# A change to a kernel

A Trainium2 kernel in raw Bass. Each change is traced through the code before it is run; then its result is given, and at the end why.

## The inputs

From the reference program:

~~~python
kernel_name = 'mk_cond_resid_d2_seqx_r2_8f828c'
~~~

The reference program's inputs, by name, type and shape:

~~~text
x: float32 [128, 128, 512]
cond_1024: float32 [128, 512]
mask_Bx1x1xS_ff0: float32 [128, 1, 1, 128]
L0_cond_c_attn_w: float32 [512, 1536]
L0_cond_c_attn_b: float32 [1536]
L0_cond_c_proj_w: float32 [512, 512]
L0_cond_c_proj_b: float32 [512]
L0_cond_uk_w: float32 [512, 512]
L0_cond_uk_b: float32 [512]
L0_cond_uv_w: float32 [512, 512]
L0_cond_uv_b: float32 [512]
L1_cond_weight: float32 [1, 512, 512, 1]
~~~

## The kernel

This version passes the check below.

~~~python
from contextlib import ExitStack
import concourse.bass as bass
from concourse import mybir
ALU = mybir.AluOpType
ACT = mybir.ActivationFunctionType
F32 = mybir.dt.float32
F32R = mybir.dt.float32r
P = 128
NB = 128
PAIRS = NB // 2
E = 512
NC = E // P
HD = 32
HC = P // HD
H = E // HD
KEYS = P + 1
IMG = P
KPAD = KEYS + 1
MASK_OUT = -10000.0
LOWEST = -3.4e38
QSCALE = float(HD) ** -0.5
WSCALE = float(E) ** -0.5
EPS = 1e-8
class Pair:
    def __init__(self, k):
        self.k = k
    def at(self, d):
        return Pair(self.k + d)
    @property
    def slot(self):
        return self.k % 2
    def count(self, per, n):
        return self.k * per + n
    def dma(self, n=1):
        return (self.k // 2 + n) * 16
    def batch(self):
        return 2 * self.k
def build(nc, x, xt, cond, mask, wqkv, bqkv, wproj, bproj, uk_w, uk_b, uv_w, uv_b, l1w, out):
    x_v = x.rearrange("b s e -> s b e")
    out_v = out.rearrange("b s e -> s b e")
    vrow_dram = nc.dram_tensor("v_rows", [NB, E], F32, kind="Internal").ap()
    pblocks = [nc.dram_tensor(f"p_blocks{b}", [HC, HD, HC, H * HD], F32, kind="Internal").ap() for b in range(2)]
    with ExitStack() as ctx:
        def sb(name, shape, dt=F32):
            return ctx.enter_context(nc.sbuf_tensor(name, shape, dt))
        def sem(name):
            return ctx.enter_context(nc.semaphore(name))
        w_hi = sb("w_hi", [P, NC, 3 * E], F32R)
        w_lo = sb("w_lo", [P, NC, 3 * E], F32R)
        wp_hi = sb("wp_hi", [P, NC, E], F32R)
        wp_lo = sb("wp_lo", [P, NC, E], F32R)
        l_hi = sb("l_hi", [P, NC, NC, P], F32R)
        l_lo = sb("l_lo", [P, NC, NC, P], F32R)
        ident0 = sb("ident0", [P, P])
        ident = sb("ident", [P, P])
        qbias = sb("qbias", [P, NC])
        kbias = sb("kbias", [P, NC])
        ukbias = sb("ukbias", [P, NC])
        uvbias = sb("uvbias", [P, NC])
        pbias = sb("pbias", [P, E])
        kimgT = sb("kimgT", [P, NB, NC])
        vimgT = sb("vimgT", [P, NB, NC])
        ysc = sb("ysc", [P, NB, NC])
        dnorm = sb("dnorm", [P, NB, NC])
        vrow = sb("vrow", [P, 2, E])
        xin = sb("xin", [P, 2, E])
        xT = sb("xT", [P, NC, 2, P])
        xb = sb("xb", [P, 2, 2, E])
        xT_hi = sb("xT_hi", [P, 2, NC, 2, P], F32R)
        xT_lo = sb("xT_lo", [P, 2, NC, 2, P], F32R)
        k_hi = sb("k_hi", [P, NC, 2, KPAD], F32R)
        k_lo = sb("k_lo", [P, NC, 2, KPAD], F32R)
        cond_st = sb("cond_st", [P, 2, E])
        v = sb("v", [P, 2, 2, E])
        S = [sb(f"S{b}", [P, H, KEYS]) for b in range(2)]
        pB = [sb(f"pB{b}", [P, 4, H, HD]) for b in range(2)]
        pT = [sb(f"pT{b}", [P, 4, H, HD]) for b in range(2)]
        aT_hi = sb("aT_hi", [P, 2, NC, P], F32R)
        aT_lo = sb("aT_lo", [P, 2, NC, P], F32R)
        yx = sb("yx", [P, NC, 2, P])
        yx_hi = sb("yx_hi", [P, NC, 2, P], F32R)
        yx_lo = sb("yx_lo", [P, NC, 2, P], F32R)
        maskb = sb("maskb", [P, 2, 2, KEYS])
        nmax = sb("nmax", [P, 2, H])
        pmax = sb("pmax", [P, 2, H])
        zsum = sb("zsum", [P, 2, H])
        rz = sb("rz", [P, 2, H])
        q_hi, q_lo = (t[:].rearrange("p b c q -> p (b c q)").rearrange("p (c b q) -> p c b q", c=NC, b=2)
                      for t in (aT_hi, aT_lo))
        qc_hi, qc_lo = (t[:].rearrange("p b c q -> p (b c q)").rearrange("p (c q) -> p c q", c=NC)
                        for t in (aT_hi, aT_lo))
        att = ctx.enter_context(nc.psum_tensor("att", [P, 4, 512], F32))
        A = ctx.enter_context(nc.psum_tensor("A", [P, 2, 512], F32))
        B = ctx.enter_context(nc.psum_tensor("B", [P, 2, 512], F32))
        def rows_of(ap):
            return ap.rearrange("p (o i) -> p o i", o=NC)
        flat_S = [s[:].rearrange("p h k -> p (h k)") for s in S]
        flat_xb = xb[:].rearrange("p a b e -> p (a b e)")
        flat_pB = [t[:].rearrange("p j h q -> p (j h q)") for t in pB]
        stages = flat_S[0], flat_S[1], flat_xb, flat_pB[0]
        w_stage = [ap[:, 0:3 * E] for ap in stages]
        uk_nat = rows_of(flat_pB[1])
        uv_nat = [ap[:, 3 * E:4 * E] for ap in stages]
        wp_stage = flat_xb
        l_nat = [flat_S[d // 3][:, E * (d % 3):E * (d % 3) + E] for d in range(NC)]
        w_sq = flat_pB[1].rearrange("p (c d s) -> p c d s", c=NC, d=NC)
        uT = [v[:, 0, 0, :], v[:, 0, 1, :], v[:, 1, 0, :], v[:, 1, 1, :]]
        cond_nat, condT = cond_st[:, 0], cond_st[:, 1].rearrange("p (c b) -> p c b", c=NC)
        yx_flat = yx[:].rearrange("p c b t -> p (c b t)")
        uvb_bc, ysq = yx_flat[:, 0:E], yx_flat[:, E:2 * E].rearrange("p (c b) -> p c b", c=NC)
        vb_bc, vrow_st = vrow[:, 1, :], vrow[:, 0, :]
        dn_u, dn_r, dn_t = (ap.rearrange("p (d b) -> p d b", d=NC) for ap in (uvb_bc, cond_st[:, 0], cond_st[:, 1]))
        w_loaded = [sem(f"w_loaded{n}") for n in range(NC)]
        cond_loaded, uk_loaded, uv_loaded = sem("cond_loaded"), sem("uk_loaded"), sem("uv_loaded")
        l_loaded, wp_loaded, bias_loaded = sem("l_loaded"), sem("wp_loaded"), sem("bias_loaded")
        ident_ready, mask_zero, k_zero = sem("ident_ready"), sem("mask_zero"), sem("k_zero")
        w_hi_done, w_lo_done = sem("w_hi_done"), sem("w_lo_done")
        unit_done = sem("unit_done")
        unit_kept = sem("unit_kept")
        l_lo_done = sem("l_lo_done")
        vrow_ready, vrow_stored = sem("vrow_ready"), sem("vrow_stored")
        dn_step, dn_root = sem("dn_step"), sem("dn_root")
        x_loaded, xt_loaded = sem("x_loaded"), sem("xt_loaded")
        mask_loaded = [sem(f"mask_loaded{n}") for n in range(2)]
        stored = [sem(f"stored{n}") for n in range(2)]
        vrow_loaded = sem("vrow_loaded")
        xhi_done = sem("xhi_done")
        xlo_done = sem("xlo_done")
        k_done, q_done, v_done = sem("k_done"), sem("q_done"), sem("v_done")
        khi_done, qhi_done, v_kept = sem("khi_done"), sem("qhi_done"), sem("v_kept")
        s_done, s_kept = sem("s_done"), sem("s_kept")
        sel_done = sem("sel_done")
        klo_done, qlo_done = sem("klo_done"), sem("qlo_done")
        rowmax_done, max_done = sem("rowmax_done"), sem("max_done")
        exp_done = sem("exp_done")
        rz_done = sem("rz_done")
        norm_done = sem("norm_done")
        blocks_done = sem("blocks_done")
        p_sent = [sem(f"p_sent{b}") for b in range(2)]
        p_placed = [sem(f"p_placed{b}") for b in range(2)]
        av_done = sem("av_done")
        ahi_done, alo_done = sem("ahi_done"), sem("alo_done")
        proj_done = sem("proj_done")
        xb_done = sem("xb_done")
        x1_done = sem("x1_done")
        yx_done = sem("yx_done")
        yhi_done, ylo_done = sem("yhi_done"), sem("ylo_done")
        l1_done = sem("l1_done")
        out_done = sem("out_done")
        block = ctx.enter_context(nc.Block())
        def columns(unit, c):
            return unit[:, c // 2, 256 * (c % 2):256 * (c % 2) + 256]
        def run_pairs(step):
            for k in range(PAIRS):
                step(Pair(k), k > 0, k < PAIRS - 1)
        LAST = Pair(PAIRS - 1)
        COND, Y, UK, KIMG, UV, VIMG, VROW, L1, DN = 0, 1, 2, 6, 7, 11, 12, 13, 17
        def bank(u):
            return att[:, u % 4, :]
        def chunked(u):
            return bank(u).rearrange("p (c n) -> p c n", c=NC)
        @block.sync
        def _(sp):
            def load_x(p):
                sp.dma_start(xin[:], x_v[:, bass.ds(p.batch(), 2), :]).then_inc(x_loaded, 16)
            def load_xt(p):
                sp.dma_start(xT[:].rearrange("p c b t -> p (c b t)"), xt[p.k]).then_inc(xt_loaded, 16)
            def load_mask(p):
                rows = mask[bass.ds(p.batch(), 2), 0, 0, :].partition_broadcast(P)
                sp.dma_start(maskb[:, p.slot, :, 0:P], rows).then_inc(mask_loaded[p.slot], 16)
            def load_vrow(p):
                rows = vrow_dram[bass.ds(p.batch(), 2), :].partition_broadcast(P)
                sp.dma_start(vrow[:], rows).then_inc(vrow_loaded, 16)
            w_v = wqkv.rearrange("(c p) n -> p c n", p=P)
            sp.dma_start(cond_nat, cond).then_inc(cond_loaded, 16)
            load_xt(Pair(0))
            sp.dma_start(uk_nat, uk_w.rearrange("(o p) i -> p o i", p=P)).then_inc(uk_loaded, 16)
            for c in range(NC):
                sp.dma_start(w_stage[c], w_v[:, c, :]).then_inc(w_loaded[c], 16)
                if c == 0:
                    for dst, src in ((qbias, bqkv[0:E]), (kbias, bqkv[E:2 * E]), (ukbias, uk_b), (uvbias, uv_b)):
                        sp.dma_start(dst[:], src.rearrange("(c p) -> p c", p=P),
                                     allow_slow_non_contiguous=True).then_inc(bias_loaded, 16)
                    for dst, src in ((pbias[:], bproj), (vb_bc, bqkv[2 * E:3 * E]), (uvb_bc, uv_b)):
                        sp.dma_start(dst, src.partition_broadcast(P)).then_inc(bias_loaded, 16)
            for o in range(NC):
                sp.dma_start(uv_nat[o], uv_w[P * o:P * o + P, :]).then_inc(uv_loaded, 16)
            sp.wait_ge(w_hi_done, 2)
            sp.wait_ge(w_lo_done, 2)
            l_v = l1w[0, :, :, 0].rearrange("(s d) i -> d s i", d=NC)
            for d in range(NC):
                sp.dma_start(l_nat[d], l_v[d]).then_inc(l_loaded, 16)
            sp.wait_ge(w_hi_done, 3)
            sp.wait_ge(w_lo_done, 3)
            sp.wait_ge(unit_done, UV + NC)
            sp.dma_start(rows_of(wp_stage), wproj.rearrange("(c p) n -> p c n", p=P)).then_inc(wp_loaded, 16)
            sp.wait_ge(mask_zero, 1)
            load_mask(Pair(0))
            sp.wait_ge(vrow_ready, 2)
            sp.dma_start(vrow_dram, vrow_st).then_inc(vrow_stored, 16)
            load_x(Pair(0))
            sp.wait_ge(xlo_done, 1)
            load_xt(Pair(1))
            sp.wait_ge(vrow_stored, 16)
            load_vrow(Pair(0))
            def place_p(p, b):
                sp.wait_ge(blocks_done, p.count(2, b + 1))
                if p.k:
                    sp.wait_ge(av_done, p.at(-1).count(2, b + 1))
                    sp.wait_ge(p_placed[b], p.count(16, 0))
                for i in range(HC):
                    sp.dma_start(pblocks[b][:, :, i, :].rearrange("j a f -> a j f"),
                                 pB[b][HD * i:HD * i + HD].rearrange("p j h q -> p j (h q)")).then_inc(p_sent[b], 16)
            def take_p(p, b):
                sp.wait_ge(p_sent[b], p.count(64, 64))
                sp.dma_start(pT[b][:].rearrange("p i h q -> p i (h q)"),
                             pblocks[b].rearrange("j a i f -> (j a) i f")).then_inc(p_placed[b], 16)
            def store(q):
                sp.wait_ge(out_done, q.count(2, 2))
                sp.dma_start(out_v[:, bass.ds(q.batch(), 2), :], xb[:, q.slot]).then_inc(stored[q.slot], 16)
            def step(p, back, ahead):
                if p.k > 1:
                    store(p.at(-2))
                if ahead:
                    if back:
                        sp.wait_ge(max_done, p.at(-1).count(2, 2))
                    load_mask(p.at(1))
                    sp.wait_ge(v_kept, p.count(2, 2))
                    load_vrow(p.at(1))
                if p.k + 2 < PAIRS:
                    sp.wait_ge(xlo_done, p.at(1).count(1, 1))
                    load_xt(p.at(2))
                place_p(p, 0)
                take_p(p, 0)
                place_p(p, 1)
                if ahead:
                    sp.wait_ge(xb_done, p.count(1, 1))
                    load_x(p.at(1))
                take_p(p, 1)
            run_pairs(step)
            store(LAST.at(-1))
            store(LAST)
            for n in range(2):
                sp.wait_ge(stored[n], 16 * (PAIRS // 2))
        @block.gpsimd
        def _(pool):
            nc.gpsimd.memset(ident0[:], 0.0).then_inc(ident_ready, 1)
            pool.wait_ge(ident_ready, 1)
            nc.gpsimd.affine_select(out=ident[:], in_=ident0[:], compare_op=ALU.not_equal, fill=1.0, base=0,
                                    pattern=[[-1, P]], channel_multiplier=1).then_inc(ident_ready, 1)
            nc.gpsimd.memset(maskb[:, :, :, IMG:KEYS], 0.0).then_inc(mask_zero, 1)
            for t in (k_hi, k_lo):
                nc.gpsimd.memset(t[:, :, :, KEYS:KPAD].bitcast(F32), 0.0).then_inc(k_zero, 1)
            mask_out = pool.to_reg(MASK_OUT)
            def scale_y(q, b):
                pool.wait_ge(x1_done, q.count(2, b + 1))
                nc.gpsimd.tensor_tensor(
                    yx[:, :, b, :], xb[:, q.slot, b].rearrange("p (c l) -> p c l", c=NC),
                    ysc[:, q.batch() + b, :].unsqueeze(2).to_broadcast([P, NC, P]),
                    ALU.mult).then_inc(yx_done, 1)
            def normalize(p, b, chunks):
                pool.wait_ge(rz_done, p.count(2, b + 1))
                for c in chunks:
                    heads = slice(HC * c, HC * c + HC)
                    s = S[b][:, heads, 0:P]
                    nc.gpsimd.tensor_tensor(s, s, rz[:, b, heads].unsqueeze(2).to_broadcast([P, HC, P]),
                                            ALU.mult).then_inc(norm_done, 1)
            def add_bias(p):
                pool.wait_ge(x_loaded, p.count(16, 16))
                if p.k == 0:
                    pool.wait_ge(bias_loaded, 16 * 7)
                    pool.wait_ge(w_hi_done, NC + 1)
                    pool.wait_ge(w_lo_done, NC + 1)
                if p.k > 1:
                    pool.wait_ge(stored[p.slot], p.at(-2).dma())
                nc.gpsimd.tensor_tensor(xb[:, p.slot], xin[:],
                                        pbias[:].unsqueeze(1).to_broadcast([P, 2, E]), ALU.add).then_inc(xb_done, 1)
            def step(p, back, ahead):
                for b in range(2):
                    for g in range(2):
                        pool.wait_ge(s_kept, p.count(4, 2 * b + g + 1))
                        s = S[b][:, 8 * g:8 * g + 8, 0:P]
                        nc.gpsimd.affine_select(out=s, in_=s, compare_op=ALU.is_ge, fill=mask_out, base=0,
                                                pattern=[[0, 8], [-1, P]], channel_multiplier=1)\
                            .then_inc(sel_done, 1)
                normalize(p, 0, range(NC))
                if back:
                    scale_y(p.at(-1), 0)
                normalize(p, 1, range(0, 1))
                if back:
                    scale_y(p.at(-1), 1)
                normalize(p, 1, range(1, NC))
                add_bias(p)
            run_pairs(step)
            scale_y(LAST, 0)
            scale_y(LAST, 1)
        @block.scalar
        def _(act):
            def keep_xT_hi(p):
                act.wait_ge(xt_loaded, p.count(16, 16))
                if p.k > 1:
                    act.wait_ge(v_done, p.at(-2).count(2, 2))
                nc.scalar.activation(xT_hi[:, p.slot], xT[:], ACT.Copy).then_inc(xhi_done, 1)
            def keep_q_hi(p):
                for c in range(NC):
                    if c % 2 == 0:
                        act.wait_ge(q_done, p.count(2, c // 2 + 1))
                    last = nc.scalar.activation(qc_hi[:, c, :], columns(B, c), ACT.Identity, bias=qbias[:, c:c + 1])
                    if c % 2:
                        last.then_inc(qhi_done, 1)
            def keep_k_hi(p):
                act.wait_ge(k_done, p.count(1, 1))
                for c in range(NC):
                    nc.scalar.activation(k_hi[:, c, :, 0:P],
                                         columns(A, c).rearrange("p (b t) -> p b t", b=2), ACT.Identity,
                                         bias=kbias[:, c:c + 1])
                nc.scalar.activation(k_hi[:, :, :, IMG].rearrange("p c b -> p b c"),
                                     kimgT[:, bass.ds(p.batch(), 2), :], ACT.Copy).then_inc(khi_done, 1)
            def exps(p, b, heads):
                if heads[0] == 0:
                    act.wait_ge(max_done, p.count(2, b + 1))
                for h in heads:
                    last = nc.scalar.activation(S[b][:, h, :], S[b][:, h, :], ACT.Exp, bias=nmax[:, b, h:h + 1],
                                                accum_out=zsum[:, b, h:h + 1])
                if h == H - 1:
                    last.then_inc(exp_done, 1)
            def keep_yx_hi(q, b):
                act.wait_ge(yx_done, q.count(2, b + 1))
                nc.scalar.activation(yx_hi[:, :, b], yx[:, :, b], ACT.Copy).then_inc(yhi_done, 1)
            def keep_unit(u, out_ap, in_ap):
                act.wait_ge(unit_done, u + 1)
                return nc.scalar.activation(out_ap, in_ap, ACT.Copy)
            def keep_image(u, dst, bias):
                act.wait_ge(unit_done, u + 1)
                for c in range(NC):
                    last = nc.scalar.activation(dst[:, :, c], bank(u)[:, P * c:P * c + P], ACT.Identity,
                                                bias=bias[:, c:c + 1])
                last.then_inc(unit_kept, 1)
            def keep_w_hi(c):
                act.wait_ge(w_loaded[c], 16)
                nc.scalar.activation(w_hi[:, c, :], w_stage[c], ACT.Copy).then_inc(w_hi_done, 1)
            keep_unit(COND, condT, chunked(COND)).then_inc(unit_kept, 1)
            keep_unit(Y, ysc[:].rearrange("p b c -> p c b"), chunked(Y))
            nc.scalar.activation(ysq, chunked(Y), ACT.Square).then_inc(unit_kept, 1)
            keep_xT_hi(Pair(0))
            for n in range(NC):
                keep_unit(UK + n, uT[n], bank(UK + n)).then_inc(unit_kept, 1)
            keep_w_hi(0)
            keep_w_hi(1)
            act.wait_ge(bias_loaded, 16 * 7)
            keep_image(KIMG, kimgT, ukbias)
            keep_w_hi(2)
            keep_w_hi(3)
            act.wait_ge(unit_kept, KIMG + 1)
            keep_k_hi(Pair(0))
            for n in range(NC):
                keep_unit(UV + n, uT[n], bank(UV + n)).then_inc(unit_kept, 1)
            keep_q_hi(Pair(0))
            keep_image(VIMG, vimgT, uvbias)
            act.wait_ge(w_lo_done, NC)
            for c in range(NC):
                keep_unit(L1 + c, l_hi[:, c].rearrange("p d s -> p (d s)"), bank(L1 + c))
                nc.scalar.activation(w_sq[:, c].rearrange("p d s -> p (d s)"), bank(L1 + c),
                                     ACT.Square).then_inc(unit_kept, 1)
            act.wait_ge(wp_loaded, 16)
            nc.scalar.activation(wp_hi[:].rearrange("p c n -> p (c n)"), wp_stage, ACT.Copy).then_inc(w_hi_done, 1)
            def step(p, back, ahead):
                if ahead:
                    keep_xT_hi(p.at(1))
                for n in range(4):
                    act.wait_ge(s_done, p.count(4, n + 1))
                    if back and n % 2 == 0:
                        act.wait_ge(blocks_done, p.at(-1).count(2, n // 2 + 1))
                    heads = slice(8 * (n % 2), 8 * (n % 2) + 8)
                    scores = att[:, :, 0:2 * KPAD].rearrange("p j (c k) -> p j c k", c=2)
                    nc.scalar.activation(S[n // 2][:, heads, :].rearrange("p (c j) k -> p j c k", c=2),
                                         scores[:, :, :, 0:KEYS], ACT.Copy, scale=QSCALE).then_inc(s_kept, 1)
                exps(p, 0, range(0, 12))
                if back:
                    keep_aT_hi(p.at(-1), 0)
                exps(p, 0, range(12, H))
                if back:
                    keep_aT_hi(p.at(-1), 1)
                exps(p, 1, range(H))
                if back:
                    keep_yx_hi(p.at(-1), 0)
                if ahead:
                    keep_k_hi(p.at(1))
                if back:
                    keep_yx_hi(p.at(-1), 1)
                if not back:
                    act.wait_ge(dn_step, 1)
                    nc.scalar.activation(dn_r, dn_u, ACT.Sqrt).then_inc(dn_root, 1)
                if ahead:
                    keep_q_hi(p.at(1))
            def keep_aT_hi(p, b):
                act.wait_ge(av_done, p.count(2, b + 1))
                for c in range(NC):
                    last = nc.scalar.activation(aT_hi[:, b, c, :], att[:, b, P * c:P * c + P], ACT.Identity,
                                                bias=vimgT[:, p.batch() + b, c:c + 1])
                last.then_inc(ahi_done, 1)
            run_pairs(step)
            keep_aT_hi(LAST, 0)
            keep_aT_hi(LAST, 1)
            keep_yx_hi(LAST, 0)
            keep_yx_hi(LAST, 1)
        @block.vector
        def _(dve):
            def splits_low(out_ap, in_ap, hi_ap):
                return nc.vector.tensor_tensor(out_ap, in_ap, hi_ap.bitcast(F32), ALU.subtract)
            def keep_xT_lo(p):
                dve.wait_ge(xhi_done, p.count(1, 1))
                splits_low(xT_lo[:, p.slot], xT[:], xT_hi[:, p.slot]).then_inc(xlo_done, 1)
            def keep_k_lo(p):
                dve.wait_ge(khi_done, p.count(1, 1))
                for c in range(NC):
                    nc.vector.scalar_tensor_tensor(
                        out=k_lo[:, c, :, 0:P], in0=columns(A, c).rearrange("p (b t) -> p b t", b=2),
                        scalar=kbias[:, c:c + 1], in1=k_hi[:, c, :, 0:P].bitcast(F32), op0=ALU.add, op1=ALU.subtract)
                nc.vector.tensor_tensor(
                    k_lo[:, :, :, IMG].rearrange("p c b -> p b c"),
                    kimgT[:, bass.ds(p.batch(), 2), :], k_hi[:, :, :, IMG].bitcast(F32).rearrange("p c b -> p b c"),
                    ALU.subtract).then_inc(klo_done, 1)
            def keep_q_lo(p, half):
                dve.wait_ge(qhi_done, p.count(2, half + 1))
                for c in range(2 * half, 2 * half + 2):
                    last = nc.vector.scalar_tensor_tensor(
                        out=qc_lo[:, c, :], in0=columns(B, c), scalar=qbias[:, c:c + 1],
                        in1=qc_hi[:, c, :].bitcast(F32), op0=ALU.add, op1=ALU.subtract)
                last.then_inc(qlo_done, 1)
            def keep_v(p, b):
                dve.wait_ge(vrow_loaded, p.count(16, 16))
                dve.wait_ge(v_done, p.count(2, b + 1))
                nc.vector.tensor_tensor(v[:, p.slot, b, :], B[:, b, :], vrow[:, b, :], ALU.add).then_inc(v_kept, 1)
            def row_max(p, b, g):
                dve.wait_ge(mask_loaded[p.slot], p.dma())
                dve.wait_ge(sel_done, p.count(4, 2 * b + g + 1))
                for h in range(8 * g, 8 * g + 8):
                    last = nc.vector.tensor_tensor_reduce(
                        out=S[b][:, h, :], in0=S[b][:, h, :], in1=maskb[:, p.slot, b, :], scale=1.0, scalar=LOWEST,
                        op0=ALU.add, op1=ALU.max, accum_out=pmax[:, b, h:h + 1])
                if g == 0:
                    return
                last.then_inc(rowmax_done, 1)
                dve.wait_ge(rowmax_done, p.count(2, b + 1))
                nc.vector.tensor_scalar(nmax[:, b, :], pmax[:, b, :], -1.0, None, ALU.mult).then_inc(max_done, 1)
            def invert_sum(p, b):
                dve.wait_ge(exp_done, p.count(2, b + 1))
                nc.vector.reciprocal(rz[:, b, :], zsum[:, b, :]).then_inc(rz_done, 1)
            def transpose_blocks(p, b):
                dve.wait_ge(norm_done, p.count(8, 4 * b + 4))
                if p.k:
                    dve.wait_ge(p_sent[b], p.count(64, 0))
                nc.vector.transpose(pB[b][:].rearrange("p j h q -> p h j q"), S[b][:, :, 0:P]).then_inc(blocks_done, 1)
            def first_residual(q, b):
                if b == 0:
                    dve.wait_ge(xb_done, q.count(1, 1))
                dve.wait_ge(proj_done, q.count(2, b + 1))
                nc.vector.tensor_tensor(xb[:, q.slot, b], B[:, b, :], xb[:, q.slot, b], ALU.add).then_inc(x1_done, 1)
            def keep_yx_lo(q, b):
                dve.wait_ge(yhi_done, q.count(2, b + 1))
                splits_low(yx_lo[:, :, b], yx[:, :, b], yx_hi[:, :, b]).then_inc(ylo_done, 1)
            def demodulate(q, unit):
                for a in range(2):
                    dve.wait_ge(l1_done, q.count(2, a + 1))
                    for d in range(2 * a, 2 * a + 2):
                        for b in range(2):
                            x1 = xb[:, q.slot, b, P * d:P * d + P]
                            last = nc.vector.scalar_tensor_tensor(
                                out=x1, in0=columns(unit, d)[:, P * b:P * b + P],
                                scalar=dnorm[:, q.batch() + b, d:d + 1], in1=x1, op0=ALU.mult, op1=ALU.add)
                    last.then_inc(out_done, 1)
            def keep_aT_lo(p, b):
                dve.wait_ge(ahi_done, p.count(2, b + 1))
                for c in range(NC):
                    last = nc.vector.scalar_tensor_tensor(
                        out=aT_lo[:, b, c, :], in0=att[:, b, P * c:P * c + P],
                        scalar=vimgT[:, p.batch() + b, c:c + 1], in1=aT_hi[:, b, c, :].bitcast(F32),
                        op0=ALU.add, op1=ALU.subtract)
                last.then_inc(alo_done, 1)
            keep_xT_lo(Pair(0))
            for c in range(NC):
                dve.wait_ge(w_hi_done, c + 1)
                splits_low(w_lo[:, c, :], w_stage[c], w_hi[:, c, :]).then_inc(w_lo_done, 1)
            dve.wait_ge(bias_loaded, 16 * 7)
            nc.vector.tensor_tensor(vb_bc, vb_bc, uvb_bc, ALU.subtract).then_inc(vrow_ready, 1)
            keep_k_lo(Pair(0))
            keep_q_lo(Pair(0), 0)
            keep_q_lo(Pair(0), 1)
            dve.wait_ge(unit_done, VROW + 1)
            dve.wait_ge(vrow_ready, 1)
            nc.vector.tensor_tensor(vrow_st, vb_bc, bank(VROW), ALU.subtract).then_inc(vrow_ready, 1)
            for c in range(NC):
                dve.wait_ge(unit_kept, L1 + c)
                splits_low(l_lo[:, c].rearrange("p d s -> p (d s)"), bank(L1 + c),
                           l_hi[:, c].rearrange("p d s -> p (d s)")).then_inc(l_lo_done, 1)
            dve.wait_ge(w_hi_done, NC + 1)
            splits_low(wp_lo[:].rearrange("p c n -> p (c n)"), wp_stage,
                       wp_hi[:].rearrange("p c n -> p (c n)")).then_inc(w_lo_done, 1)
            def take_demod_sum():
                dve.wait_ge(unit_done, DN + 1)
                nc.vector.tensor_scalar(dn_u, chunked(DN), WSCALE * WSCALE, EPS, ALU.mult, ALU.add)\
                    .then_inc(dn_step, 1)
            def invert_demod_root():
                dve.wait_ge(dn_root, 1)
                nc.vector.reciprocal(dn_t, dn_r).then_inc(dn_step, 1)
                dve.wait_ge(dn_step, 2)
                nc.vector.tensor_tensor(dn_r, dn_t, dn_t, ALU.mult).then_inc(dn_step, 1)
                dve.wait_ge(dn_step, 3)
                nc.vector.tensor_tensor(dn_r, dn_r, dn_u, ALU.mult).then_inc(dn_step, 1)
                dve.wait_ge(dn_step, 4)
                nc.vector.tensor_scalar(dn_r, dn_r, -0.5, 1.5, ALU.mult, ALU.add).then_inc(dn_step, 1)
                dve.wait_ge(dn_step, 5)
                nc.vector.scalar_tensor_tensor(out=dnorm[:].rearrange("p b d -> p d b"), in0=dn_t, scalar=WSCALE,
                                               in1=dn_r, op0=ALU.mult, op1=ALU.mult).then_inc(dn_step, 1)
                dve.wait_ge(dn_step, 6)
            def step(p, back, ahead):
                if ahead:
                    keep_xT_lo(p.at(1))
                row_max(p, 0, 0)
                row_max(p, 0, 1)
                row_max(p, 1, 0)
                row_max(p, 1, 1)
                keep_v(p, 0)
                if not back:
                    keep_v(p, 1)
                    take_demod_sum()
                if back:
                    keep_aT_lo(p.at(-1), 0)
                invert_sum(p, 0)
                if back:
                    keep_aT_lo(p.at(-1), 1)
                    keep_v(p, 1)
                    first_residual(p.at(-1), 0)
                transpose_blocks(p, 0)
                if back:
                    first_residual(p.at(-1), 1)
                invert_sum(p, 1)
                if back:
                    keep_yx_lo(p.at(-1), 0)
                if ahead:
                    keep_k_lo(p.at(1))
                if back:
                    keep_yx_lo(p.at(-1), 1)
                if not back:
                    invert_demod_root()
                if ahead:
                    keep_q_lo(p.at(1), 0)
                if back:
                    transpose_blocks(p, 1)
                if ahead:
                    keep_q_lo(p.at(1), 1)
                if not back:
                    transpose_blocks(p, 1)
                if back:
                    demodulate(p.at(-1), A)
            run_pairs(step)
            keep_aT_lo(LAST, 0)
            keep_aT_lo(LAST, 1)
            first_residual(LAST, 0)
            first_residual(LAST, 1)
            keep_yx_lo(LAST, 0)
            keep_yx_lo(LAST, 1)
            demodulate(LAST, A)
        @block.tensor
        def _(pe):
            def transpose(out_ap, in_ap):
                return nc.tensor.transpose(out_ap, in_ap, ident[:])
            def three_products(out_ap, lhs_rhs_pairs):
                n = len(lhs_rhs_pairs)
                for i, ((l_h, l_l), (r_h, r_l)) in enumerate(lhs_rhs_pairs):
                    nc.tensor.matmul(out_ap, l_h, r_h, start=(i == 0), stop=False)
                    nc.tensor.matmul(out_ap, l_h, r_l, start=False, stop=False)
                    last = nc.tensor.matmul(out_ap, l_l, r_h, start=False, stop=(i == n - 1))
                return last
            def x_moving(p, n):
                return tuple(t[:, p.slot, n].rearrange("p b t -> p (b t)") for t in (xT_hi, xT_lo))
            def project_k(p, half):
                pe.wait_ge(xlo_done, p.count(1, 1))
                if p.k > 0:
                    pe.wait_ge(klo_done, p.at(-1).count(1, 1))
                if p.k > 2:
                    pe.wait_ge(out_done, p.at(-3).count(2, 2))
                for c in range(2 * half, 2 * half + 2):
                    w = slice(E + P * c, E + P * c + P)
                    last = three_products(columns(A, c), [((w_hi[:, n, w], w_lo[:, n, w]), x_moving(p, n))
                                                          for n in range(NC)])
                if half:
                    last.then_inc(k_done, 1)
            def project_q(p, back):
                for c in range(NC):
                    if p.k > 1 and c % 2 == 0:
                        pe.wait_ge(x1_done, p.at(-2).count(2, c // 2 + 1))
                    w = slice(P * c, P * c + P)
                    last = three_products(columns(B, c), [((w_hi[:, n, w], w_lo[:, n, w]), x_moving(p, n))
                                                          for n in range(NC)])
                    if c % 2:
                        last.then_inc(q_done, 1)
            def project_v(p):
                for b in range(2):
                    pe.wait_ge(qlo_done, p.count(2, b + 1))
                    for n in range(NC):
                        x_h, x_l, w_h, w_l = xT_hi[:, p.slot, n, b, :], xT_lo[:, p.slot, n, b, :], w_hi[:, n, 2 * E:], w_lo[:, n, 2 * E:]
                        for m, (left, right) in enumerate(((x_h, w_h), (x_h, w_l), (x_l, w_h))):
                            last = nc.tensor.matmul(B[:, b, :], left, right, start=(n == m == 0),
                                                    stop=(n == NC - 1 and m == 2))
                            if n == NC - 1 and m == 2:
                                last.then_inc(v_done, 1)
                            yield
            def scores_and_v(p, back):
                v_steps = project_v(p)
                if not back:
                    for _ in range(3 * NC):
                        next(v_steps)
                    pe.wait_ge(unit_kept, L1 + NC - 1)
                    pe.wait_ge(l_lo_done, NC)
                pe.wait_ge(qlo_done, p.count(2, 2))
                pe.wait_ge(klo_done, p.count(1, 1))
                if not back:
                    pe.wait_ge(k_zero, 2)
                if p.k > 1:
                    pe.wait_ge(alo_done, p.at(-2).count(2, 2))
                for n in range(4):
                    b = n // 2
                    if n:
                        pe.wait_ge(s_kept, p.count(4, n))
                    for half in range(2):
                        c = 2 * (n % 2) + half
                        to = slice(KPAD * half, KPAD * half + KPAD)
                        for m, (q, k) in enumerate(((q_hi, k_hi), (q_hi, k_lo), (q_lo, k_hi))):
                            for j in range(HC):
                                rows = slice(HD * j, HD * j + HD)
                                last = nc.tensor.matmul(att[:, j, to], q[rows, c, b, :], k[rows, c, b, :],
                                                        start=(m == 0), stop=(m == 2))
                    last.then_inc(s_done, 1)
                    for _ in range(6):
                        next(v_steps, None)
            def attend(p, b):
                pe.wait_ge(p_placed[b], p.count(16, 16))
                for h in range(H):
                    c, j = h // HC, h % HC
                    last = nc.tensor.matmul(att[HD * j:HD * j + HD, b, P * c:P * c + P],
                                            v[:, p.slot, b, HD * h:HD * h + HD], pT[b][:, :, h, :],
                                            start=True, stop=True)
                last.then_inc(av_done, 1)
            def project_out(q, b):
                pe.wait_ge(alo_done, q.count(2, b + 1))
                last = three_products(B[:, b, :], [((aT_hi[:, b, n, :], aT_lo[:, b, n, :]),
                                                    (wp_hi[:, n, :], wp_lo[:, n, :])) for n in range(NC)])
                last.then_inc(proj_done, 1)
            def modulated(q, unit):
                pe.wait_ge(ylo_done, q.count(2, 2))
                for d in range(NC):
                    last = three_products(columns(unit, d), [
                        ((l_hi[:, c, d, :], l_lo[:, c, d, :]),
                         (yx_hi[:, c].rearrange("p b l -> p (b l)"), yx_lo[:, c].rearrange("p b l -> p (b l)")))
                        for c in range(NC)])
                    if d % 2:
                        last.then_inc(l1_done, 1)
            def transposes(u, blocks):
                for n, block_ap in enumerate(blocks):
                    last = transpose(bank(u)[:, P * n:P * n + P], block_ap)
                last.then_inc(unit_done, 1)
            def image(u):
                for o in range(NC):
                    for n in range(NC):
                        last = nc.tensor.matmul(bank(u)[:, P * o:P * o + P], uT[n][:, P * o:P * o + P],
                                                condT[:, n, :], start=(n == 0), stop=(n == NC - 1))
                last.then_inc(unit_done, 1)
            pe.wait_ge(ident_ready, 2)
            pe.wait_ge(cond_loaded, 16)
            transposes(COND, [cond_nat[:, P * c:P * c + P] for c in range(NC)])
            by_chunk = cond_nat.rearrange("p (s c) -> p c s", c=NC)
            transposes(Y, [by_chunk[:, c, :] for c in range(NC)])
            pe.wait_ge(uk_loaded, 16)
            for n in range(NC):
                if n >= 2:
                    pe.wait_ge(unit_kept, n - 1)
                transposes(UK + n, [uk_nat[:, o, P * n:P * n + P] for o in range(NC)])
            pe.wait_ge(unit_kept, UK + NC)
            image(KIMG)
            pe.wait_ge(w_lo_done, NC)
            for half in range(2):
                project_k(Pair(0), half)
            pe.wait_ge(uv_loaded, 16 * NC)
            pe.wait_ge(unit_kept, KIMG + 1)
            for n in range(NC):
                transposes(UV + n, [uv_nat[o][:, P * n:P * n + P] for o in range(NC)])
            project_q(Pair(0), 0)
            pe.wait_ge(unit_kept, UV + NC)
            image(VIMG)
            for n in range(NC):
                last = nc.tensor.matmul(bank(VROW), condT[:, n, :], uT[n], start=(n == 0), stop=(n == NC - 1))
            last.then_inc(unit_done, 1)
            pe.wait_ge(l_loaded, 16 * NC)
            l_by_chunk = [rows.rearrange("p (s c) -> p c s", c=NC) for rows in l_nat]
            for c in range(NC):
                if c == 2:
                    pe.wait_ge(unit_kept, VIMG + 1)
                if c == 3:
                    pe.wait_ge(vrow_ready, 2)
                transposes(L1 + c, [l_by_chunk[d][:, c, :] for d in range(NC)])
            def demod_sums(p):
                pe.wait_ge(s_kept, p.count(4, 4))
                for d in range(NC):
                    for c in range(NC):
                        last = nc.tensor.matmul(bank(DN)[:, P * d:P * d + P], w_sq[:, c, d, :], ysq[:, c, :],
                                                start=(c == 0), stop=(c == NC - 1))
                last.then_inc(unit_done, 1)
            def step(p, back, ahead):
                scores_and_v(p, back)
                if not back:
                    demod_sums(p)
                if ahead:
                    project_k(p.at(1), 0)
                pe.wait_ge(s_kept, p.count(4, 4))
                if back:
                    for b in range(2):
                        attend(p.at(-1), b)
                if ahead:
                    project_k(p.at(1), 1)
                if p.k == 1:
                    pe.wait_ge(w_lo_done, NC + 1)
                for b in range(2):
                    pe.wait_ge(v_kept, p.count(2, b + 1))
                    if back:
                        project_out(p.at(-1), b)
                if ahead:
                    project_q(p.at(1), back)
                    pe.wait_ge(klo_done, p.at(1).count(1, 1))
                if not back:
                    pe.wait_ge(dn_step, 1)
                if back:
                    modulated(p.at(-1), A)
            run_pairs(step)
            pe.wait_ge(alo_done, LAST.at(-1).count(2, 2))
            for b in range(2):
                attend(LAST, b)
            pe.wait_ge(out_done, LAST.at(-1).count(2, 2))
            pe.wait_ge(x1_done, LAST.at(-1).count(2, 2))
            for b in range(2):
                project_out(LAST, b)
            modulated(LAST, A)
_INS = ['x', 'cond_1024', 'mask_Bx1x1xS_ff0', 'L0_cond_c_attn_w', 'L0_cond_c_attn_b', 'L0_cond_c_proj_w',
        'L0_cond_c_proj_b', 'L0_cond_uk_w', 'L0_cond_uk_b', 'L0_cond_uv_w', 'L0_cond_uv_b', 'L1_cond_weight']
def kernel(**inputs):
    import numpy as _np
    import concourse.bacc as _bacc
    from concourse import mybir as _mybir
    from concourse.bass_utils import run_bass_kernel_spmd as _run
    nc = _bacc.Bacc("TRN2", target_bir_lowering=False, num_devices=1, dynamic_dma_scratch_size=1024)
    arrays, args = {}, []
    for name in _INS:
        a = _np.ascontiguousarray(inputs[name])
        arrays[f"in_{name}"] = a
        args.append(nc.dram_tensor(f"in_{name}", a.shape, _mybir.dt.from_np(a.dtype), kind="ExternalInput").ap())
        if name == 'x':
            t = a.reshape(PAIRS, 2, P, NC, P).transpose(0, 4, 3, 1, 2)
            arrays["in_xt"] = _np.ascontiguousarray(t.reshape(PAIRS, P, NC * 2 * P))
            args.append(nc.dram_tensor("in_xt", (PAIRS, P, NC * 2 * P), _mybir.dt.float32, kind="ExternalInput").ap())
    args.append(nc.dram_tensor("out_0", (NB, P, E), _mybir.dt.float32, kind="ExternalOutput").ap())
    build(nc, *args)
    r = _run(nc, [arrays], core_ids=[0])
    return r.results[0]["out_0"]
~~~

## The check

Each version is built for the chip and then run in the instruction-level simulator with its race detector on. The run must end, and the outputs must be finite and agree with the reference within bounds. A version can fail by a data race, a semaphore race, a deadlock, NaN or inf, wrong values, a read of memory that it has not written, or a refusal by the build. The simulator fills memory that was never written with NaN and refuses most reads of bytes that still belong to an earlier tile.

## Change 1, to the kernel above

~~~diff
--- before.py
+++ after.py
@@ -138,6 +138,8 @@
         blocks_done = sem("blocks_done")
         p_sent = [sem(f"p_sent{b}") for b in range(2)]
         p_placed = [sem(f"p_placed{b}") for b in range(2)]
+        turned = sem("turned")
+        turned_act, turned_dve = sem("turned_act"), sem("turned_dve")
         av_done = sem("av_done")
         ahi_done, alo_done = sem("ahi_done"), sem("alo_done")
         proj_done = sem("proj_done")
@@ -147,6 +149,12 @@
         yhi_done, ylo_done = sem("yhi_done"), sem("ylo_done")
         l1_done = sem("l1_done")
         out_done = sem("out_done")
+        late = att[:, 2:4]
+        y_hi, y_lo = k_hi[:, :, :, 0:P], k_lo[:, :, :, 0:P]
+        def turned_bank(b, c):
+            return att[:, 2 + c % 2, :]
+        def turned_heads(b, c):
+            return turned_bank(b, c).rearrange("p (h i q) -> p i h q", h=HC, i=HC), pT[b][:, :, HC * c:HC * c + HC, :]
         block = ctx.enter_context(nc.Block())
         def columns(unit, c):
             return unit[:, c // 2, 256 * (c % 2):256 * (c % 2) + 256]
@@ -221,6 +229,8 @@
             def step(p, back, ahead):
                 if p.k > 1:
                     store(p.at(-2))
+                if not ahead:
+                    return
                 if ahead:
                     if back:
                         sp.wait_ge(max_done, p.at(-1).count(2, 2))
@@ -239,9 +249,13 @@
                 take_p(p, 1)
             run_pairs(step)
             store(LAST.at(-1))
-            store(LAST)
+            for a in range(2):
+                cols = slice(2 * P * a, 2 * P * a + 2 * P)
+                sp.wait_ge(out_done, LAST.count(2, a + 1))
+                sp.dma_start(out_v[:, bass.ds(LAST.batch(), 2), cols],
+                             xb[:, LAST.slot, :, cols]).then_inc(stored[LAST.slot], 16)
             for n in range(2):
-                sp.wait_ge(stored[n], 16 * (PAIRS // 2))
+                sp.wait_ge(stored[n], 16 * (PAIRS // 2 + (n == LAST.slot)))
         @block.gpsimd
         def _(pool):
             nc.gpsimd.memset(ident0[:], 0.0).then_inc(ident_ready, 1)
@@ -286,10 +300,11 @@
                 normalize(p, 0, range(NC))
                 if back:
                     scale_y(p.at(-1), 0)
-                normalize(p, 1, range(0, 1))
+                if ahead:
+                    normalize(p, 1, range(0, 1))
                 if back:
                     scale_y(p.at(-1), 1)
-                normalize(p, 1, range(1, NC))
+                normalize(p, 1, range(1 if ahead else 0, NC))
                 add_bias(p)
             run_pairs(step)
             scale_y(LAST, 0)
@@ -324,9 +339,9 @@
                                                 accum_out=zsum[:, b, h:h + 1])
                 if h == H - 1:
                     last.then_inc(exp_done, 1)
-            def keep_yx_hi(q, b):
+            def keep_yx_hi(q, b, hi=yx_hi):
                 act.wait_ge(yx_done, q.count(2, b + 1))
-                nc.scalar.activation(yx_hi[:, :, b], yx[:, :, b], ACT.Copy).then_inc(yhi_done, 1)
+                nc.scalar.activation(hi[:, :, b], yx[:, :, b], ACT.Copy).then_inc(yhi_done, 1)
             def keep_unit(u, out_ap, in_ap):
                 act.wait_ge(unit_done, u + 1)
                 return nc.scalar.activation(out_ap, in_ap, ACT.Copy)
@@ -375,12 +390,15 @@
                     scores = att[:, :, 0:2 * KPAD].rearrange("p j (c k) -> p j c k", c=2)
                     nc.scalar.activation(S[n // 2][:, heads, :].rearrange("p (c j) k -> p j c k", c=2),
                                          scores[:, :, :, 0:KEYS], ACT.Copy, scale=QSCALE).then_inc(s_kept, 1)
-                exps(p, 0, range(0, 12))
+                cuts = (12, H) if ahead else (6, 12)
+                exps(p, 0, range(0, cuts[0]))
                 if back:
                     keep_aT_hi(p.at(-1), 0)
-                exps(p, 0, range(12, H))
+                exps(p, 0, range(cuts[0], cuts[1]))
                 if back:
                     keep_aT_hi(p.at(-1), 1)
+                if not ahead:
+                    exps(p, 0, range(cuts[1], H))
                 exps(p, 1, range(H))
                 if back:
                     keep_yx_hi(p.at(-1), 0)
@@ -399,11 +417,17 @@
                     last = nc.scalar.activation(aT_hi[:, b, c, :], att[:, b, P * c:P * c + P], ACT.Identity,
                                                 bias=vimgT[:, p.batch() + b, c:c + 1])
                 last.then_inc(ahi_done, 1)
+            def keep_turned(b, c):
+                act.wait_ge(turned, NC * b + c + 1)
+                src, dst = turned_heads(b, c)
+                nc.scalar.activation(dst, src, ACT.Copy).then_inc(turned_act, 1)
             run_pairs(step)
+            keep_turned(1, 0)
             keep_aT_hi(LAST, 0)
+            keep_turned(1, 2)
             keep_aT_hi(LAST, 1)
-            keep_yx_hi(LAST, 0)
-            keep_yx_hi(LAST, 1)
+            keep_yx_hi(LAST, 0, y_hi)
+            keep_yx_hi(LAST, 1, y_hi)
         @block.vector
         def _(dve):
             def splits_low(out_ap, in_ap, hi_ap):
@@ -457,9 +481,13 @@
                     dve.wait_ge(xb_done, q.count(1, 1))
                 dve.wait_ge(proj_done, q.count(2, b + 1))
                 nc.vector.tensor_tensor(xb[:, q.slot, b], B[:, b, :], xb[:, q.slot, b], ALU.add).then_inc(x1_done, 1)
-            def keep_yx_lo(q, b):
+            def keep_yx_lo(q, b, hi=yx_hi, lo=yx_lo):
                 dve.wait_ge(yhi_done, q.count(2, b + 1))
-                splits_low(yx_lo[:, :, b], yx[:, :, b], yx_hi[:, :, b]).then_inc(ylo_done, 1)
+                splits_low(lo[:, :, b], yx[:, :, b], hi[:, :, b]).then_inc(ylo_done, 1)
+            def keep_turned(b, c):
+                dve.wait_ge(turned, NC * b + c + 1)
+                src, dst = turned_heads(b, c)
+                nc.vector.tensor_copy(dst, src).then_inc(turned_dve, 1)
             def demodulate(q, unit):
                 for a in range(2):
                     dve.wait_ge(l1_done, q.count(2, a + 1))
@@ -521,6 +549,8 @@
                 row_max(p, 0, 1)
                 row_max(p, 1, 0)
                 row_max(p, 1, 1)
+                if not ahead:
+                    return last_step(p)
                 keep_v(p, 0)
                 if not back:
                     keep_v(p, 1)
@@ -554,14 +584,32 @@
                     transpose_blocks(p, 1)
                 if back:
                     demodulate(p.at(-1), A)
+            def last_step(p):
+                keep_v(p, 0)
+                keep_aT_lo(p.at(-1), 0)
+                keep_v(p, 1)
+                invert_sum(p, 0)
+                keep_aT_lo(p.at(-1), 1)
+                first_residual(p.at(-1), 0)
+                first_residual(p.at(-1), 1)
+                keep_turned(0, 0)
+                keep_turned(0, 1)
+                invert_sum(p, 1)
+                keep_turned(0, 2)
+                keep_turned(0, 3)
+                keep_turned(1, 1)
+                keep_aT_lo(p, 0)
+                keep_turned(1, 3)
+                keep_yx_lo(p.at(-1), 0)
+                keep_yx_lo(p.at(-1), 1)
+                keep_aT_lo(p, 1)
+                first_residual(p, 0)
+                first_residual(p, 1)
+                keep_yx_lo(p, 0, y_hi, y_lo)
+                keep_yx_lo(p, 1, y_hi, y_lo)
+                demodulate(p.at(-1), A)
+                demodulate(p, late)
             run_pairs(step)
-            keep_aT_lo(LAST, 0)
-            keep_aT_lo(LAST, 1)
-            first_residual(LAST, 0)
-            first_residual(LAST, 1)
-            keep_yx_lo(LAST, 0)
-            keep_yx_lo(LAST, 1)
-            demodulate(LAST, A)
         @block.tensor
         def _(pe):
             def transpose(out_ap, in_ap):
@@ -636,7 +684,12 @@
                     for _ in range(6):
                         next(v_steps, None)
             def attend(p, b):
-                pe.wait_ge(p_placed[b], p.count(16, 16))
+                if p.k == LAST.k:
+                    pe.wait_ge(turned_dve, NC + 2 * b)
+                    if b:
+                        pe.wait_ge(turned_act, 2)
+                else:
+                    pe.wait_ge(p_placed[b], p.count(16, 16))
                 for h in range(H):
                     c, j = h // HC, h % HC
                     last = nc.tensor.matmul(att[HD * j:HD * j + HD, b, P * c:P * c + P],
@@ -648,13 +701,12 @@
                 last = three_products(B[:, b, :], [((aT_hi[:, b, n, :], aT_lo[:, b, n, :]),
                                                     (wp_hi[:, n, :], wp_lo[:, n, :])) for n in range(NC)])
                 last.then_inc(proj_done, 1)
-            def modulated(q, unit):
+            def modulated(q, unit, hi=yx_hi, lo=yx_lo):
                 pe.wait_ge(ylo_done, q.count(2, 2))
                 for d in range(NC):
                     last = three_products(columns(unit, d), [
                         ((l_hi[:, c, d, :], l_lo[:, c, d, :]),
-                         (yx_hi[:, c].rearrange("p b l -> p (b l)"), yx_lo[:, c].rearrange("p b l -> p (b l)")))
-                        for c in range(NC)])
+                         (hi[:, c], lo[:, c])) for c in range(NC)])
                     if d % 2:
                         last.then_inc(l1_done, 1)
             def transposes(u, blocks):
@@ -730,17 +782,29 @@
                     pe.wait_ge(klo_done, p.at(1).count(1, 1))
                 if not back:
                     pe.wait_ge(dn_step, 1)
-                if back:
+                if back and ahead:
                     modulated(p.at(-1), A)
+            def turn_p(p, b):
+                for c in range(NC):
+                    pe.wait_ge(norm_done, p.count(8, NC * b + c + 1))
+                    if b and c == 2:
+                        pe.wait_ge(turned_act, 1)
+                    elif b or c >= 2:
+                        pe.wait_ge(turned_dve, NC + 1 if b and c == 3 else NC * b + c - 1)
+                    for j in range(HC):
+                        last = transpose(turned_bank(b, c)[:, P * j:P * j + P], S[b][:, HC * c + j, 0:P])
+                    last.then_inc(turned, 1)
             run_pairs(step)
+            turn_p(LAST, 0)
             pe.wait_ge(alo_done, LAST.at(-1).count(2, 2))
-            for b in range(2):
-                attend(LAST, b)
-            pe.wait_ge(out_done, LAST.at(-1).count(2, 2))
+            attend(LAST, 0)
+            turn_p(LAST, 1)
+            attend(LAST, 1)
             pe.wait_ge(x1_done, LAST.at(-1).count(2, 2))
             for b in range(2):
                 project_out(LAST, b)
-            modulated(LAST, A)
+            modulated(LAST.at(-1), A)
+            modulated(LAST, late, y_hi, y_lo)
 _INS = ['x', 'cond_1024', 'mask_Bx1x1xS_ff0', 'L0_cond_c_attn_w', 'L0_cond_c_attn_b', 'L0_cond_c_proj_w',
         'L0_cond_c_proj_b', 'L0_cond_uk_w', 'L0_cond_uk_b', 'L0_cond_uv_w', 'L0_cond_uv_b', 'L1_cond_weight']
 def kernel(**inputs):
~~~

### Trace

1. The diff, hunk by hunk.
 - New semaphores `turned`, `turned_act`, `turned_dve`; views `late = att[:, 2:4]`, `y_hi`/`y_lo` over `k_hi`/`k_lo`; `turned_bank` (att banks 2, 3) and `turned_heads` (bank to `pT`).
 - SP: step 63 returns after `store(61)`; the last store is split into two column halves on `stored[1]`; final wait altered.
 - Pool: in step 63, `normalize(p, 1, ...)` runs whole after both `scale_y`.
 - ACT: exps of b=0 cut at 6, 12 in step 63; `keep_turned(1,0)` and `(1,2)`; `keep_yx_hi(LAST)` goes to `y_hi`.
 - DVE: `last_step` replaces step 63 and the tail; `transpose_blocks(63)` is gone.
 - PE: `attend(LAST)` waits on the turned semaphores; `modulated` takes hi/lo; `turn_p` added; `modulated(62)` moved to the tail; the `out_done` wait removed.

2. Does the PE transpose give the same layout as the old DRAM path? The old path: the DVE block transpose gives pB[32i+a, j, h, q] = S[32i+q, h, 32j+a], and the DMAs give pT[32j+a, i, h, q]. So pT[key, i, h, q] = S[32i+q, h, key]. The new path: `transpose(turned_bank(b, c)[:, P * j:P * j + P], S[b][:, HC * c + j, 0:P])` puts key on partitions and query 0..127 at column 128j. `"p (h i q) -> p i h q"` with h=4, i=4 and q=32 inferred reads head j, query 32i+q. The destination `pT[b][:, :, 4c:4c+4, :]` has shape [128,4,4,32], equal to the source. Values match.

3. Bank reuse for b=0. c=0 goes to bank 2 and c=1 to bank 3; the last readers there were the score copies, covered by `pe.wait_ge(s_kept, p.count(4, 4))` in step 63. c=2 waits `turned_dve` 1, which is DVE's copy (0,0) of bank 2. c=3 waits 2, the copy (0,1) of bank 3. The DVE order (0,0),(0,1),(0,2),(0,3),(1,1),(1,3) gives values 1 to 6.

4. Bank reuse for b=1. c=0: 4+0-1 = 3, copy (0,2), bank 2. c=1: 4, copy (0,3), bank 3. c=2: `turned_act` 1, ACT's (1,0), bank 2. c=3: NC+1 = 5, DVE's (1,1), bank 3. All match. Readers wait `turned` ≥ 4b+c+1: ACT 5 and 7, DVE 1 to 4, 6 and 8.
 `attend(63, 0)` waits `turned_dve` 4; `attend(63, 1)` waits 6 and `turned_act` 2. All eight pieces of pT are covered.

5. Could the pT writes meet `attend(62)` still reading pT, or its DMA fill? `turned` is incremented by PE after `attend(62)`, and matmuls start and complete in program order, as the Trainium skill's TensorE page states. `attend(62)` waited `p_placed` 1008, and SP's step 62 issued that `take_p`. Step 63 issues none because SP returned.

6. Is S final when PE reads it? `norm_done` is awaited at 504+4b+c+1. Pool raises 505..508 for b=0 and 509..512 for b=1 in chunk order, since `range(1 if ahead else 0, NC)` is 0..3. The exps: 0..5, 6..11, then `exps(p, 0, range(cuts[1], H))` contains head 15, so `exp_done` fires once, after all heads. In earlier steps cuts (12, 16) reproduce the old calls.

7. Deadlock, DVE in step 63. `keep_v(0)`; `keep_aT_lo(62,0)`; `keep_v(1)`; `invert_sum(0)` needs exp_done 127, which ACT reaches after `keep_aT_hi(62,1)`, needing only av_done 126. `first_residual(62)` needs proj_done 125 and 126, which need v_kept 127, 128 and alo_done 125, 126, all earlier on DVE. Copies (0,0),(0,1) need pool's `normalize(63,0)`, freed by rz_done. `invert_sum(1)` needs exps b=1, which ACT runs before `keep_yx_hi(62,0)`. Pool reaches `normalize(63,1)` after `scale_y(62,1)`, whose x1_done 126 precedes the copies.
 Copies (0,2),(0,3) free `attend(63,0)`. ACT's (1,0) needs turned 5, with no need of aT(63). DVE's (1,1) needs 6, and precedes `keep_aT_lo(63,0)`, so PE's c=3 gets its 5. `keep_aT_lo(63,0)` needs ahi 127, from av_done 127, issued before `turn_p(LAST,1)`. Copy (1,3) then frees `attend(63,1)`. No cycle here.

8. The tail of DVE. `keep_yx_lo(62)` needs `keep_yx_hi(62)`, in ACT's step 63. `keep_aT_lo(63,1)`, then `first_residual(63)` after `project_out(63)`, which waits x1_done 126 and alo 127, 128. `keep_yx_lo(63)` follows pool's `scale_y(LAST)` on x1_done 127, 128 and does not need `demodulate(62)`. PE's `modulated(62)` needs ylo 126, then `modulated(63)` needs 128; `demodulate(62)` and `(63)` follow in the same l1_done order. It closes.

9. The removed `pe.wait_ge(out_done, LAST.at(-1).count(2, 2))`: who now protects A? `modulated(62, A)` overwrites what `demodulate(61)` read. It waits ylo_done 126, raised by a DVE instruction behind `demodulate(61)`; DVE is strict FIFO per the Trainium skill's TensorE page, and the increments in between depend on PE round trips as well. `modulated(63)` uses banks 2 and 3 instead, so A needs nothing more. Banks 2 and 3 were last read by copies (1,2) and (1,3), both awaited at `attend(63,1)`.

10. yx, y_hi and y_lo. `scale_y(63)` overwrites yx after x1_done 127, and `first_residual(63,0)` stands behind both `keep_yx_lo(62)` on DVE. `keep_yx_hi(LAST, 0, y_hi)` writes `k_hi`, last read by scores(63) on PE and by `keep_k_lo(63)`; yx_done 127 descends from proj_done 127, long behind both. yx_hi for 62 stays untouched while `modulated(62)` reads it, which is why the other buffer is used.
 The moving operand `hi[:, c]` is [128,2,128] with row pitch 130, against a [128,256] output. `attend` already has a three-dimensional moving operand against a two-dimensional output, and scores read `k_hi` at these b starts. The column written is 0:P only, all of what is read.

11. aT. ACT writes aT_hi(63,b) after av_done 127, 128, behind `project_out(62)` in PE order; `attend(63)` overwrites att banks 0 and 1 after alo_done 126, past both readers of 62. B is guarded by x1_done 126.

12. Output. `store(62)` waits out_done 126. Halves wait 127 and 128; `demodulate` group a covers d=2a, 2a+1, columns 256a..256a+255, the slice sent. `stored[1]`: 31 stores for 1..61, plus two, is 33×16 = 528, the wait for n=1; slot 0 waits 512. Pool's `add_bias(63)` waits 496, met only by the 31 earlier stores, since the last two descend from that add. The wait is not ambiguous.

13. Legality. The copies read fp32 PSUM on ACT and DVE into fp32 SBUF with three free dims; Pool touches no PSUM. The transposes are fp32 into fp32 with `ident`, as the condition transposes. No new SBUF or PSUM space is allocated.

14. Weighing: no fault was met in any count. The riskiest access is `modulated(LAST, late, ...)` over banks 2 and 3 that ACT and DVE had been emptying; `turned_dve` 6 and `turned_act` 2 in `attend` close it. The next is A without its `out_done` wait, closed by ylo_done 126. The forecast is that the version should pass.

Verdict before the run: it passes the check (chance of passing: 90 in 100).

### Result

The version passed the check. It also gave the right result on a Trainium2 chip.

## Why change 1 passed

A near version failed with a semaphore race:

~~~text
SemaphoreRace: PE (I-36984) waits for semaphore $153 turned_kept >= 5, which can be met by Activation (I-8243) (incremented it to 5) and also by DVE (I-14848) (incremented it to 6): on hardware the wait may pass after either.
~~~

From that version to this one:

~~~diff
--- before.py
+++ after.py
@@ -139,5 +139,6 @@
         p_sent = [sem(f"p_sent{b}") for b in range(2)]
         p_placed = [sem(f"p_placed{b}") for b in range(2)]
-        turned, turned_kept = sem("turned"), sem("turned_kept")
+        turned = sem("turned")
+        turned_act, turned_dve = sem("turned_act"), sem("turned_dve")
         av_done = sem("av_done")
         ahi_done, alo_done = sem("ahi_done"), sem("alo_done")
@@ -420,5 +421,5 @@
                 act.wait_ge(turned, NC * b + c + 1)
                 src, dst = turned_heads(b, c)
-                nc.scalar.activation(dst, src, ACT.Copy).then_inc(turned_kept, 1)
+                nc.scalar.activation(dst, src, ACT.Copy).then_inc(turned_act, 1)
             run_pairs(step)
             keep_turned(1, 0)
@@ -487,5 +488,5 @@
                 dve.wait_ge(turned, NC * b + c + 1)
                 src, dst = turned_heads(b, c)
-                nc.vector.tensor_copy(dst, src).then_inc(turned_kept, 1)
+                nc.vector.tensor_copy(dst, src).then_inc(turned_dve, 1)
             def demodulate(q, unit):
                 for a in range(2):
@@ -685,5 +686,7 @@
             def attend(p, b):
                 if p.k == LAST.k:
-                    pe.wait_ge(turned_kept, NC * b + NC)
+                    pe.wait_ge(turned_dve, NC + 2 * b)
+                    if b:
+                        pe.wait_ge(turned_act, 2)
                 else:
                     pe.wait_ge(p_placed[b], p.count(16, 16))
@@ -785,6 +788,8 @@
                 for c in range(NC):
                     pe.wait_ge(norm_done, p.count(8, NC * b + c + 1))
-                    if NC * b + c >= 2:
-                        pe.wait_ge(turned_kept, NC * b + c - 1)
+                    if b and c == 2:
+                        pe.wait_ge(turned_act, 1)
+                    elif b or c >= 2:
+                        pe.wait_ge(turned_dve, NC + 1 if b and c == 3 else NC * b + c - 1)
                     for j in range(HC):
                         last = transpose(turned_bank(b, c)[:, P * j:P * j + P], S[b][:, HC * c + j, 0:P])
~~~

The likeliest place to break was the reuse of att banks 2 and 3 in `turn_p(LAST, 1)`, where two engines drain the banks: ACT copies (1,0) and (1,2), DVE copies (1,1) and (1,3). Before transposing chunk 2 into bank 2, PE must know that ACT's (1,0) has read it; before chunk 3 into bank 3, that DVE's (1,1) has. `pe.wait_ge(turned_act, 1)` and the `NC + 1` wait on `turned_dve` each count one engine, whose copies are issued in a fixed order.

The near version counted both on `turned_kept`. DVE's four b=0 copies bring it to 4; then (1,0) and (1,1) are unordered. Its wait at b=1, c=2 was `NC * b + c - 1` = 5, the only wait with that value, so it is the wait in the message. ACT or DVE can supply the fifth increment. If DVE's came first, PE could overwrite bank 2 while ACT was still reading it (that order was not run).

The rule, that a wait must not be satisfiable with an increment that it did not count and that is ordered neither after the wait nor after the increments it counted, fits the message. Elsewhere, `attend(LAST, 1)` waits `turned_dve` 6 and `turned_act` 2, covering all copies before banks 2 and 3 are reused for `late`.

The trace in hindsight. The forecast was right. Step 4 decided it: it matched b=1, c=2 to `turned_act` 1 and c=3 to `turned_dve` 5, and step 3 gave the DVE order with values 1 to 6. It did not say why two counters are used, which the near version shows. Recounted: `norm_done` 505 to 512, `p_placed` 1008, `stored` 528 and 512, the `add_bias` wait at 496, `out_done` 126 to 128; all agree. The result settles, for this checker and the chip run, the removed `out_done` wait of step 9 and the [128,2,128] moving operand of step 10. No step rested on left-out lines.

To carry over. When two engines share the draining of reused PSUM banks, check for each wait before a bank is overwritten which increments can reach its value; if an increment that the wait did not count can, and it is ordered neither after the wait nor after the counted increments, the wait does not name the reader it needs.
